# Pacing of the indirect row scatters into the expert slots and of the indirect gathers in the combine stage

A Trainium2 kernel in raw Bass, reviewed for correctness before it was run.

## The reference

~~~python
import numpy as np
import jax
import jax.numpy as jnp
def _softmax(x, axis=-1):
    return jax.nn.softmax(x, axis=axis)
def _gelu(x):
    return jax.nn.gelu(x, approximate=True)
def _silu(x):
    return jax.nn.silu(x)
def _sigmoid(x):
    return jax.nn.sigmoid(x)
def _layernorm(x, axis=-1, eps=1e-05):
    m = jnp.mean(x, axis=axis, keepdims=True)
    v = jnp.var(x, axis=axis, keepdims=True)
    return (x - m) / jnp.sqrt(v + eps)
def _scatter_add(tgt, idx, src, axis=0):
    return tgt.at[idx].add(src)
def _segment_sum(src, seg, n):
    return jax.ops.segment_sum(src, seg, n)
kernel_name = 'mk_seq_postln_d1_jaxref_r4_f3a9bd'
def setup_inputs(seed: int=0):
    np.random.seed(seed)
    _w = jnp.asarray
    def _L0_attn_setup():
        import jax, jax.numpy as jnp
        import numpy as np
        B, L, D = (2, 512, 256)
        H = 16
        DH = D // H
        def rope_tables(seq_len, dim):
            inv_freq = 1.0 / 10000.0 ** (jnp.arange(0, dim, 2, dtype=jnp.float32) / dim)
            t = jnp.arange(seq_len, dtype=jnp.float32)
            freqs = jnp.outer(t, inv_freq)
            emb = jnp.concatenate([freqs, freqs], -1)
            return (jnp.cos(emb), jnp.sin(emb))
        def rotate_half(x):
            x1, x2 = (x[..., :x.shape[-1] // 2], x[..., x.shape[-1] // 2:])
            return jnp.concatenate([-x2, x1], axis=-1)
        key = jax.random.key(seed)
        k1, k2, k3 = jax.random.split(key, 3)
        x = jax.random.normal(k1, (B, L, D), dtype=jnp.float32)
        Wqkv = jax.random.normal(k2, (D, 3 * D), dtype=jnp.float32) / np.sqrt(D)
        Wo = jax.random.normal(k3, (D, D), dtype=jnp.float32) / np.sqrt(D)
        return {'x': x, 'Wqkv': Wqkv, 'Wo': Wo}
    _L0_attn_in = _L0_attn_setup()
    def _L0_ffn_setup():
        import jax, jax.numpy as jnp
        import numpy as np
        D, H, O, E, TOPK = (256, 1024, 256, 8, 2)
        B, S = (4, 256)
        key = jax.random.key(seed)
        ks = jax.random.split(key, 12)
        std = 0.02
        return {'hidden_states': jax.random.normal(ks[0], (B, S, D), dtype=jnp.float32), 'norm_weight': jnp.ones((D,), dtype=jnp.float32), 'router_w': jax.random.normal(ks[1], (E, D), dtype=jnp.float32) * std, 'sw1': jax.random.normal(ks[2], (D, H), dtype=jnp.float32) * (1.0 / np.sqrt(D)), 'sb1': jnp.zeros((H,), dtype=jnp.float32), 'sw2': jax.random.normal(ks[3], (H, O), dtype=jnp.float32) * (1.0 / np.sqrt(H)), 'sb2': jnp.zeros((O,), dtype=jnp.float32), 'ew1': jax.random.normal(ks[4], (E, D, H), dtype=jnp.float32) * (1.0 / np.sqrt(D)), 'eb1': jnp.zeros((E, H), dtype=jnp.float32), 'ew2': jax.random.normal(ks[5], (E, H, O), dtype=jnp.float32) * (1.0 / np.sqrt(H)), 'eb2': jnp.zeros((E, O), dtype=jnp.float32)}
    _L0_ffn_in = _L0_ffn_setup()
    _d = {'L0_attn_x': _L0_attn_in['x'], 'L0_attn_Wqkv': _L0_attn_in['Wqkv'], 'L0_attn_Wo': _L0_attn_in['Wo'], 'L0_ffn_norm_weight': _L0_ffn_in['norm_weight'], 'L0_ffn_router_w': _L0_ffn_in['router_w'], 'L0_ffn_sw1': _L0_ffn_in['sw1'], 'L0_ffn_sb1': _L0_ffn_in['sb1'], 'L0_ffn_sw2': _L0_ffn_in['sw2'], 'L0_ffn_sb2': _L0_ffn_in['sb2'], 'L0_ffn_ew1': _L0_ffn_in['ew1'], 'L0_ffn_eb1': _L0_ffn_in['eb1'], 'L0_ffn_ew2': _L0_ffn_in['ew2'], 'L0_ffn_eb2': _L0_ffn_in['eb2']}
    _x0 = _d['L0_attn_x']
    _d['L0_attn_x'] = jax.random.normal(jax.random.fold_in(jax.random.key(seed), 1), (8, 512, 256), dtype=_x0.dtype)
    del _x0
    return _d
def reference(L0_attn_x, L0_attn_Wqkv, L0_attn_Wo, L0_ffn_norm_weight, L0_ffn_router_w, L0_ffn_sw1, L0_ffn_sb1, L0_ffn_sw2, L0_ffn_sb2, L0_ffn_ew1, L0_ffn_eb1, L0_ffn_ew2, L0_ffn_eb2):
    def _L0_attn_ref(x, Wqkv, Wo):
        import jax, jax.numpy as jnp
        import numpy as np
        B, L, D = (2, 512, 256)
        H = 16
        DH = D // H
        def rope_tables(seq_len, dim):
            inv_freq = 1.0 / 10000.0 ** (jnp.arange(0, dim, 2, dtype=jnp.float32) / dim)
            t = jnp.arange(seq_len, dtype=jnp.float32)
            freqs = jnp.outer(t, inv_freq)
            emb = jnp.concatenate([freqs, freqs], -1)
            return (jnp.cos(emb), jnp.sin(emb))
        def rotate_half(x):
            x1, x2 = (x[..., :x.shape[-1] // 2], x[..., x.shape[-1] // 2:])
            return jnp.concatenate([-x2, x1], axis=-1)
        b, l, d = x.shape
        qkv = (x @ Wqkv).reshape(b, l, 3, H, DH)
        q, k, v = (qkv[:, :, 0], qkv[:, :, 1], qkv[:, :, 2])
        cos, sin = rope_tables(l, DH)
        cos = cos[:, None, :]
        sin = sin[:, None, :]
        q = q * cos + rotate_half(q) * sin
        k = k * cos + rotate_half(k) * sin
        scale = DH ** (-0.5)
        scores = jnp.einsum('bqhd,bkhd->bhqk', q, k) * scale
        attn = jax.nn.softmax(scores, axis=-1)
        out = jnp.einsum('bhqk,bkhd->bqhd', attn, v)
        out = out.reshape(b, l, d)
        return out @ Wo
    def _L0_ffn_ref(hidden_states, norm_weight, router_w, sw1, sb1, sw2, sb2, ew1, eb1, ew2, eb2):
        import jax, jax.numpy as jnp
        import numpy as np
        D, H, O, E, TOPK = (256, 1024, 256, 8, 2)
        B, S = (4, 256)
        b, s, d = hidden_states.shape
        var = jnp.mean(jnp.square(hidden_states), axis=-1, keepdims=True)
        normed = hidden_states * jax.lax.rsqrt(var + 1e-08) * norm_weight
        shared = jnp.maximum(normed @ sw1 + sb1, 0.0) @ sw2 + sb2
        flat = normed.reshape(-1, d)
        T = flat.shape[0]
        probs = jax.nn.sigmoid(flat @ router_w.T)
        scores, idx = jax.lax.top_k(probs, TOPK)
        w = scores / (jnp.sum(scores, axis=-1, keepdims=True) + 1e-06)
        comb = jnp.zeros((T, E), dtype=flat.dtype)
        comb = comb.at[jnp.arange(T)[:, None], idx].add(w)
        h = jnp.maximum(jnp.einsum('td,edh->teh', flat, ew1) + eb1[None, :, :], 0.0)
        eo = jnp.einsum('teh,eho->teo', h, ew2) + eb2[None, :, :]
        routed = jnp.einsum('teo,te->to', eo, comb)
        return shared + routed.reshape(b, s, -1)
    x = L0_attn_x
    x = _layernorm(x + _L0_attn_ref(x, L0_attn_Wqkv, L0_attn_Wo), axis=-1)
    x = _layernorm(x + _L0_ffn_ref(x, L0_ffn_norm_weight, L0_ffn_router_w, L0_ffn_sw1, L0_ffn_sb1, L0_ffn_sw2, L0_ffn_sb2, L0_ffn_ew1, L0_ffn_eb1, L0_ffn_ew2, L0_ffn_eb2), axis=-1)
    return x
_drawn_inputs = setup_inputs
def setup_inputs(seed=0):
    import zlib
    import numpy as np
    out = dict(_drawn_inputs(seed))
    spreads = {'L0_ffn_norm_weight': (1.0, 0.2),
     'L0_ffn_sb1': (0.0, 0.1),
     'L0_ffn_sb2': (0.0, 0.1),
     'L0_ffn_eb1': (0.0, 0.1),
     'L0_ffn_eb2': (0.0, 0.1)}
    factors = {}
    for name, (base, spread) in spreads.items():
        noise = np.random.default_rng([zlib.crc32(name.encode()), seed]).standard_normal(out[name].shape)
        drawn = base * np.exp(spread * noise) if base else spread * noise
        out[name] = jnp.asarray(drawn.astype(out[name].dtype))
    for name, factor in factors.items():
        out[name] = (out[name] * factor).astype(out[name].dtype)
    return out
~~~

## The kernel before

This version passed the check below.

Parts that the change does not touch are left out, as marked.

~~~python
from contextlib import ExitStack
import concourse.bass as bass
from concourse import mybir
import numpy as np
F32 = mybir.dt.float32
F32R = mybir.dt.float32r
BF16 = mybir.dt.bfloat16
U32 = mybir.dt.uint32
I32 = mybir.dt.int32
ALU = mybir.AluOpType
ACT = mybir.ActivationFunctionType
AX_X = mybir.AxisListType.X
P = 128
class Steps:
    def __init__(self, nc, ctx, tag):
        self.nc, self.ctx, self.tag = nc, ctx, tag
    def sb(self, name, shape, dt):
        return self.ctx.enter_context(self.nc.sbuf_tensor(f"{self.tag}_{name}", shape, dt))
    def ps(self, name, shape, dt):
        return self.ctx.enter_context(self.nc.psum_tensor(f"{self.tag}_{name}", shape, dt))
    def sem(self, name):
        return self.ctx.enter_context(self.nc.semaphore(f"{self.tag}_{name}"))
def attention(nc, xT, Wqkv, rope_cos, rope_sin, attn_out, slots_x, norm):
    D, T = xT.shape
    DH, L = rope_cos.shape[2], P * rope_cos.shape[1]
    H = D // DH
    B = T // L
    NT = L // P
    DC = D // P
    G = 4
    HG = H // G
    U = G * NT
    NG = B * HG
    TERMS = 6
    KR = TERMS * DH
    SCALE = float(DH) ** -0.5
    A_LEAD = U + 4
    BODY = 2 * HG
    FIRST = 1
    PASSES = (NG - FIRST - 1) // BODY
    HEAD, TAIL = FIRST, FIRST + PASSES * BODY
    QK_LEAD, V_LEAD = 6, 4
    T_LEAD = A_LEAD + 8
    PROJECT_QK, ROPE, COPY_OUT, TURN_OUT, NORM_OUT = (1, 2), (2, 3, 4), 4, 8, (8, 9)
    PROJECT_V, COPY_V, SPLIT_MAX, TURN_MAX, COPY_MAX = 12, 12, 12, (13, 15), (14, U)
    PIECE_1, PIECE_2, SPREAD, SPLIT_X = 7, 13, 0, 14
    ADD_PV = 2
    RING = 4
    PR = 8
    assert NT == HG and NG % BODY == 0 and U == 16
    Q_PIECES, K_PIECES = (1, 1, 1, 2, 2, 3), (1, 2, 3, 1, 2, 1)
    assert len(Q_PIECES) == len(K_PIECES) == TERMS
    with ExitStack() as ctx:
# ... lines 54 to 67 left out
        V = a.sb("V", [P, 2, NT, H, 32], F32)
# ... lines 69 to 80 left out
        A_BANK = [0, 1, 2] * 5 + [1]
# ... lines 82 to 216 left out
        def _(pe):
# ... lines 218 to 282 left out
            def project(tile, c, it, value):
# ... lines 284 to 288 left out
                o, cols = (psX[:, 0:D], slice(2 * D, 3 * D)) if value else (psX[:, :], slice(0, 2 * D))
                rows = slice(t * P, (t + 1) * P)
                pe.matmul(o, xh[:, b % 2, c, rows], wh[:, c, cols], start=(c == 0), stop=False)
                pe.matmul(o, xh[:, b % 2, c, rows], wl[:, c, cols], start=False, stop=False)
                m = pe.matmul(o, xl[:, b % 2, c, rows], wh[:, c, cols], start=False, stop=(c == DC - 1))
                if c == DC - 1:
                    m.then_inc(s_vmm if value else s_qmm, 1)
# ... lines 296 to 375 left out
        def _(dve):
            LINKS = 4
# ... lines 378 to 477 left out
EARLY_BLOCKS = 10
# ... lines 479 to 487 left out
def norm_and_route(nc, x, attn, Wo, norm_w, router_wT, sw1, sb1c, sw2, sb2, rows, given, m):
    T, D = attn.shape
    DC, NT = D // P, given.NT
    E = router_wT.shape[1]
    NB = T // (NT * P)
    TILES = NB * NT
    SWP = DC * sw1.shape[1] // 512
    SPLIT_FROM = 6
    with ExitStack() as ctx:
# ... lines 497 to 558 left out
        def _(pool):
# ... lines 560 to 570 left out
            for i in range(TILES):
                pool.wait_ge(s_x1, i + 1)
                pool.tensor_tensor(rows[:, i, :], m.acc[:, i, :], nw[:, :], ALU.mult).then_inc(s_xw, 1)
                if SPLIT_FROM - 5 <= i < SPLIT_FROM - 5 + 4 * SWP and (i - SPLIT_FROM + 5) % 2 == 0:
                    q = (i - SPLIT_FROM + 5) // 2
# ... lines 576 to 580 left out
        SLOTS = TILES + 8
# ... lines 582 to 584 left out
        def _(pe):
            pe.wait_ge(s_id, 2)
            for slot in range(SLOTS):
# ... lines 588 to 609 left out
                if norm is not None:
# ... lines 611 to 614 left out
                    for c in range(DC):
                        ins = pe.transpose(psN[i % 2][:, c * P:(c + 1) * P], rows[:, i, c * P:(c + 1) * P], ident[:, :])
                    ins.then_inc(s_ntr, 1)
                if route is not None:
# ... lines 619 to 629 left out
        def _(act):
            act.wait_ge(s_id, 4)
            for slot in range(SLOTS):
# ... lines 633 to 651 left out
                if scale is not None:
                    i = scale
                    act.wait_ge(s_irms, i + 1)
                    act.wait_ge(s_xw, i + 1)
                    act.activation(rows[:, i, :], rows[:, i, :], ACT.Identity, scale=sd[:, i % 4, 3:4]).then_inc(s_row, 1)
                if norm is not None:
                    i = norm
# ... lines 659 to 715 left out
class Shared:
# ... lines 717 to 749 left out
        for h in range(first, last or self.HC):
            n.wait(pe, self.relu_done, self.HC, h - 3)
            ps, cols = self.psU[h % 4][:, 0:self.BL], slice(h * P, (h + 1) * P)
            for c in range(self.DC):
                pe.matmul(ps, hi[:, c, cols], self.xh[:, x, c, :], start=(c == 0), stop=False)
                pe.matmul(ps, hi[:, c, cols], self.xl[:, x, c, :], start=False, stop=False)
                ins = pe.matmul(ps, lo[:, c, cols], self.xh[:, x, c, :], start=False, stop=(c == self.DC - 1))
            ins.then_inc(self.up_done, 1)
    def relu(self, act, n, h, rounded=True):
        n.wait(act, self.up_done, self.HC, h + 1)
        n.wait(act, self.lo_ready, self.HC, h - 3)
        src = self.psU[h % 4][:, 0:self.BL]
        ins = act.activation(self.h32[:, h % 4, :], src, ACT.Relu, bias=self.m.sb1[:, h:h + 1])
        if rounded:
            ins = act.activation(self.hidden_of(n)[0][:, h, :], src, ACT.Relu, bias=self.m.sb1[:, h:h + 1])
        ins.then_inc(self.relu_done, 1)
    def hidden_hi(self, dve, n, h, before):
        n.wait(dve, self.relu_done, self.HC, h + 1)
        dve.tensor_copy(self.hidden_of(n)[0][:, h, :], self.h32[:, h % 4, :]).then_inc(self.hi_ready, 1)
        n.wait(dve, self.hi_ready, self.HC // 2, h // 2 + 1 - before * self.HC // 2)
    def hidden_lo(self, eng, n, h):
        n.wait(eng, self.relu_done, self.HC, h + 1)
        hh, hl = self.hidden_of(n)
        eng.tensor_tensor(hl[:, h, :], self.h32[:, h % 4, :], hh[:, h, :].bitcast(F32),
                          ALU.subtract).then_inc(self.lo_ready, 1)
    def down(self, pe, n, part=0, parts=1):
        hi, lo = self.m.sw2_hi, self.m.sw2_lo
        hh, hl = self.hidden_of(n)
        steps = 2 * self.HC // parts
        if part == 0:
            n.wait(pe, self.added, 1, -1)
        for step in range(part * steps, (part + 1) * steps):
            r, h = divmod(step, self.HC)
            if r == 0:
                n.wait(pe, self.lo_ready, self.HC, h + 1)
            ps, rows = self.psD[n.parity][:, r, :], slice(r * P, (r + 1) * P)
            pe.matmul(ps, hh[:, h, rows], hi[:, h, :], start=(h == 0), stop=False)
            pe.matmul(ps, hh[:, h, rows], lo[:, h, :], start=False, stop=False)
            ins = pe.matmul(ps, hl[:, h, rows], hi[:, h, :], start=False, stop=(h == self.HC - 1))
        if part == parts - 1:
            ins.then_inc(self.down_done, 1)
    def add(self, dve, n):
        n.wait(dve, self.down_done, 1, 1)
        acc = self.m.acc[:, bass.ds(n.n * 2 + self.first, 2), :]
        dve.tensor_tensor(acc, self.psD[n.parity][:, :, :], acc, ALU.add).then_inc(self.added, 1)
def shared_and_dispatch(nc, tri, marks, slots_x, rows, weights, m):
    TILES, E = m.logits.shape[1], m.logits.shape[2]
    NB = m.early_blocks
    RANK_AFTER = 1
    POOLED = 2
    LT = m.list_tile
    NL = m.tile_expert.shape[1]
    MOST = TILES * P // LT
    with ExitStack() as ctx:
        a = Steps(nc, ctx, "shr")
        trs = a.sb("trs", [P, P], F32)
        ones = a.sb("ones", [P, P], F32)
        mk = a.sb("mk", [P, marks.shape[1]], F32)
        prb = a.sb("prb", [P, TILES, E], F32)
        key = a.sb("key", [P, TILES, E], F32)
        oh = a.sb("oh", [P, 2, TILES, E], F32)
        both = a.sb("both", [P, TILES, E], F32)
        top = a.sb("top", [P, 2, TILES], F32)
        kt = a.sb("kt", [P, TILES], F32)
        den = a.sb("den", [P, TILES], F32)
        tot = a.sb("tot", [P, E, TILES], F32)
        cum = a.sb("cum", [P, E, TILES], F32)
        over = a.sb("over", [P, E, MOST], F32)
        nb = a.sb("nb", [P, E], F32)
        cb = a.sb("cb", [P, E], F32)
        base = a.sb("base", [P, E], F32)
        pos = a.sb("pos", [P, TILES, E], F32)
        spot = a.sb("spot", [P, 2, TILES], F32)
        past = a.sb("past", [P, NL, E], F32)
        tef = a.sb("tef", [P, NL], F32)
        shared = Shared(a, m, 0)
        psR = a.ps("psR", [P, 512], F32)
        psC = a.ps("psC", [P, 512], F32)
        s_k = a.sem("constants")
        s_sig = a.sem("probabilities")
        s_both = a.sem("experts_marked")
        s_rank = a.sem("ranks")
        s_bias = a.sem("bias_added")
        s_slot = a.sem("slots")
        s_tile = a.sem("tile_experts")
        s_sc = a.sem("rows_scattered")
        s_dve = a.sem("vector_chain")
        rev = mk[:, 0:E]
        thr = mk[:, E:E + MOST]
        idx = mk[:, E + MOST:E + MOST + NL]
        first = mk[:, E + MOST + NL:E + MOST + NL + TILES]
        assert marks.shape[1] == E + MOST + NL + TILES
        block = ctx.enter_context(nc.Block())
        @block.sync
        def _(sp):
            sp.dma_start(mk[:, :], marks).then_inc(s_k, 16)
            sp.dma_start(trs[:, :], tri).then_inc(s_k, 16)
            sp.wait_ge(s_tile, 1)
            weights.load_first(sp, m)
        def run(eng, blocks):
            for n in range(POOLED):
                blocks(Nth(n))
            with eng.Fori(1, NB // 2 - 1) as it:
                for k in range(2):
                    blocks(Nth(k, it))
            for n in range(NB - 2, NB):
                blocks(Nth(n))
        @block.tensor
        def _(pe):
            def do(n):
                shared.up(pe, n)
                if n.is_number(RANK_AFTER):
                    pe.wait_ge(s_both, 1)
                    pe.wait_ge(s_k, 32)
                    flat = both[:, :, :].rearrange("p t e -> p (t e)")
                    pe.matmul(psR[:, 0:TILES * E], trs[:, :], flat, start=True, stop=True)
                    pe.matmul(psC[:, 0:TILES * E], ones[:, :], flat, start=True, stop=True).then_inc(s_rank, 1)
                shared.down(pe, n)
            run(pe, do)
        @block.scalar
        def _(act):
            def do(n):
                for h in range(shared.HC):
                    shared.relu(act, n, h, rounded=h % 2 == 0 or n.is_number(0) or n.is_number(1))
                if not n.is_number(NB - 1):
                    shared.rows_hi(act, n.next())
            shared.rows_hi(act, Nth(0))
            act.activation(prb[:, :, :], m.logits[:, :, :], ACT.Sigmoid).then_inc(s_sig, 1)
            run(act, do)
        @block.vector
        def _(dve):
            done = [0]
            def link(ins):
                ins.then_inc(s_dve, 1)
                done[0] += 1
                dve.wait_ge(s_dve, done[0])
            def over_experts(v):
                return v.unsqueeze(2).to_broadcast([P, TILES, E])
            def over_tiles(v):
                return v.unsqueeze(1).to_broadcast([P, TILES, E])
            def pick(k):
                link(dve.reduce_max(top[:, k, :], prb[:, :, :], AX_X))
                link(dve.tensor_tensor(key[:, :, :], prb[:, :, :], over_experts(top[:, k, :]), ALU.is_equal))
                link(dve.tensor_tensor(key[:, :, :], key[:, :, :], over_tiles(rev), ALU.mult))
                link(dve.reduce_max(kt[:, :], key[:, :, :], AX_X))
                link(dve.tensor_tensor(oh[:, k, :, :], key[:, :, :], over_experts(kt[:, :]), ALU.is_equal))
            def choose():
                dve.wait_ge(s_k, 32)
                dve.wait_ge(s_sig, 1)
                link(dve.memset(ones[:, :], 1.0))
                pick(0)
                link(dve.scalar_tensor_tensor(prb[:, :, :].rearrange("p t e -> p (t e)"), oh[:, 0, :, :].rearrange("p t e -> p (t e)"),
                                              -2.0, prb[:, :, :].rearrange("p t e -> p (t e)"), ALU.mult, ALU.add))
                pick(1)
                dve.tensor_tensor(both[:, :, :], oh[:, 0, :, :], oh[:, 1, :, :], ALU.add).then_inc(s_both, 1)
                link(dve.tensor_tensor(den[:, :], top[:, 0, :], top[:, 1, :], ALU.add))
                link(dve.tensor_scalar(den[:, :], den[:, :], 1e-6, None, ALU.add))
                link(dve.reciprocal(den[:, :], den[:, :]))
                link(dve.tensor_tensor(m.gate[:, :, :], top[:, :, :], den[:, :].unsqueeze(1).to_broadcast([P, 2, TILES]), ALU.mult))
            def place():
                dve.wait_ge(s_rank, 1)
                link(dve.tensor_copy(tot[:, :, :], psC[:, 0:TILES * E].rearrange("p (t e) -> p e t", e=E)))
                for e in range(E):
                    link(dve.tensor_tensor_scan(cum[:, e, :], first, tot[:, e, :], 0.0, ALU.mult, ALU.add))
                link(dve.tensor_tensor(over[:, :, :], cum[:, :, TILES - 1:TILES].to_broadcast([P, E, MOST]),
                                       thr.unsqueeze(1).to_broadcast([P, E, MOST]), ALU.is_gt))
                link(dve.reduce_sum(nb[:, :], over[:, :, :], AX_X))
                link(dve.tensor_tensor_scan(cb[:, :], first[:, 0:E], nb[:, :], 0.0, ALU.mult, ALU.add))
                link(dve.tensor_tensor(base[:, :], cb[:, :], nb[:, :], ALU.subtract))
                link(dve.tensor_scalar(base[:, :], base[:, :], float(LT), None, ALU.mult))
                link(dve.tensor_tensor(cum[:, :, :], cum[:, :, :], tot[:, :, :], ALU.subtract))
                link(dve.tensor_tensor(pos[:, :, :], psR[:, 0:TILES * E].rearrange("p (t e) -> p t e", e=E),
                                       cum[:, :, :].rearrange("p e t -> p t e"), ALU.add))
                link(dve.tensor_tensor(pos[:, :, :], pos[:, :, :], over_tiles(base[:, :]), ALU.add))
                for k in range(2):
                    link(dve.tensor_tensor(key[:, :, :], pos[:, :, :], oh[:, k, :, :], ALU.mult))
                    link(dve.reduce_sum(spot[:, k, :], key[:, :, :], AX_X))
                dve.tensor_copy(m.slot[:, :, :], spot[:, :, :]).then_inc(s_slot, 1)
                link(dve.tensor_tensor(past[:, :, :], idx.unsqueeze(2).to_broadcast([P, NL, E]),
                                       cb[:, :].unsqueeze(1).to_broadcast([P, NL, E]), ALU.is_ge))
                link(dve.reduce_sum(tef[:, :], past[:, :, :], AX_X))
                link(dve.tensor_scalar(tef[:, :], tef[:, :], float(E - 1), None, ALU.min))
                dve.tensor_copy(m.tile_expert[:, :], tef[:, :]).then_inc(s_tile, 1)
            def add_bias(n, j):
                n.wait(dve, shared.added, 1, -1 if j == 0 else 0)
                some = m.acc[:, bass.ds(n.n * 4 + (2 * j - 8), 2), :]
                dve.tensor_tensor(some, some, m.sb2[:, :].unsqueeze(1).to_broadcast([P, 2, m.sb2.shape[1]]), ALU.add).then_inc(s_bias, 1)
            def do(n):
                for h in range(shared.HC):
                    if h % 2 == 1:
                        shared.hidden_hi(dve, n, h, POOLED)
                    shared.hidden_lo(dve, n, h)
                if not n.is_number(NB - 1):
                    shared.rows_lo(dve, n.next())
                add_bias(n, 0)
                n.wait(dve, s_bias, 2, -3)
                shared.add(dve, n.before())
                add_bias(n, 1)
            assert 2 * (NB - 2) == TILES // 2
            shared.rows_lo(dve, Nth(0))
            choose()
            shared.rows_lo(dve, Nth(1))
            shared.rows_lo(dve, Nth(2))
            shared.add(dve, Nth(0))
            place()
            with dve.Fori(1, NB // 2 - 1) as it:
                for k in range(2):
                    do(Nth(k, it))
            for n in range(NB - 2, NB):
                do(Nth(n))
            dve.wait_ge(s_bias, 2 * (NB - 2))
            shared.add(dve, Nth(NB - 1))
        @block.gpsimd
        def _(pool):
            for n in range(POOLED):
                for h in range(shared.HC):
                    shared.hidden_lo(pool, Nth(n), h)
            pool.wait_ge(s_slot, 1)
            for i in range(TILES):
                for k in range(2):
                    pool.indirect_dma_start(slots_x, bass.IndirectOffsetOnAxis(ap=m.slot[:, k, i:i + 1], axis=0),
                                            rows[:, i, :], None).then_inc(s_sc, 16)
            pool.wait_ge(s_sc, 16 * 2 * TILES)
class ExpertWeights:
    def __init__(self, nc, ctx, ew1, eb1c, ew2, eb2):
        a = Steps(nc, ctx, "ew")
        E, D, HID = ew1.shape
        self.last = E - 1
        self.w1 = [a.sb("w1_0", [P, D // P, HID], F32)]
        self.w2 = [a.sb("w2_0", [P, HID // P, D], F32)]
        self.b1 = a.sb("b1", [P, 2, HID // P], F32)
        self.b2 = a.sb("b2", [P, 2, D], F32)
        self.s_w1 = [a.sem(f"w1_loaded{i}") for i in range(2)]
        self.s_w2 = [a.sem(f"w2_loaded{i}") for i in range(2)]
        self.s_b1 = [a.sem(f"b1_loaded{i}") for i in range(2)]
        self.s_b2 = [a.sem(f"b2_loaded{i}") for i in range(2)]
        self.sources = ew1, eb1c, ew2, eb2
    def add_second(self, a):
        for w in (self.w1, self.w2):
            w.append(a.sb(f"w{len(w)}_{w[0].shape[1]}", [P, w[0].shape[1], w[0].shape[2]], F32))
    def load_w1(self, sp, k, e):
        src = self.sources[0]
        sp.dma_start(self.w1[k][:, :, :], src[bass.ds(e, 1)].rearrange("o (c p) h -> p (o c) h", p=P)).then_inc(self.s_w1[k], 16)
    def load_b1(self, sp, k, e):
        sp.dma_start(self.b1[:, k, :], self.sources[1][bass.ds(e, 1)].rearrange("o p h -> p (o h)")).then_inc(self.s_b1[k], 16)
    def load_w2(self, sp, k, e):
        src = self.sources[2]
        sp.dma_start(self.w2[k][:, :, :], src[bass.ds(e, 1)].rearrange("o (c p) d -> p (o c) d", p=P)).then_inc(self.s_w2[k], 16)
    def load_b2(self, sp, k, e):
        sp.dma_start(self.b2[:, k, :], self.sources[3][bass.ds(e, 1), :].to_broadcast([P, self.b2.shape[2]])).then_inc(self.s_b2[k], 16)
    def load_first(self, sp, m):
        e = sp.value_load(m.tile_expert[0:1, 0:1], min_val=0, max_val=self.last)
        for load in (self.load_w1, self.load_b1, self.load_w2, self.load_b2):
            load(sp, 0, e)
def experts(nc, slots_x, weights, slots_y, m):
    w1, w2, b1, b2 = weights.w1, weights.w2, weights.b1, weights.b2
    s_w1, s_w2, s_b1, s_b2 = weights.s_w1, weights.s_w2, weights.s_b1, weights.s_b2
    D, HID = slots_x.shape[1], w1[0].shape[2]
    DC, HC = D // P, HID // P
    LT = m.list_tile
    NL = m.tile_expert.shape[1]
    RT = LT // P
    WP = HC // 2
    assert NL % 2 == 1 and RT * D == 512 and DC * LT == 512
    with ExitStack() as ctx:
        a = Steps(nc, ctx, "exp")
        weights.add_second(a)
        ident = a.sb("ident", [P, P], F32)
        w1h = a.sb("w1h", [P, DC, HID], F32R)
        w1l = a.sb("w1l", [P, DC, HID], F32R)
        w2h = a.sb("w2h", [P, HC, D], F32R)
        w2l = a.sb("w2l", [P, HC, D], F32R)
        xs = a.sb("xs", [P, 2, RT, D], F32)
        xh = a.sb("xh", [P, 2, DC, LT], F32R)
        xl = a.sb("xl", [P, 2, DC, LT], F32R)
        hh = a.sb("hh", [P, HC, LT], F32R)
        hl = a.sb("hl", [P, HC, LT], F32R)
        ys = a.sb("ys", [P, 2, RT, D], F32)
        psT = a.ps("psT", [P, DC, LT], F32)
        psU = [a.ps(f"psU{i}", [P, 2, LT], F32) for i in range(WP)]
        psD = [a.ps(f"psD{i}", [P, RT, D], F32) for i in range(2)]
        s_id = a.sem("identity")
        s_x = [a.sem(f"rows_loaded{i}") for i in range(2)]
        s_tr = a.sem("rows_turned")
        s_xh, s_xl = a.sem("rows_hi"), a.sem("rows_lo")
        s_w1h, s_w1l = a.sem("w1_hi"), a.sem("w1_lo")
        s_w2h, s_w2l = a.sem("w2_hi"), a.sem("w2_lo")
        s_up = a.sem("up")
        s_rel = a.sem("relu")
        s_hh, s_hl = a.sem("hidden_hi"), a.sem("hidden_lo")
        s_dn = a.sem("down")
        s_y = a.sem("outputs")
        s_st = [a.sem(f"stored{i}") for i in range(2)]
        x_tile = slots_x.rearrange("(n r p) d -> n p r d", r=RT, p=P)
        y_tile = slots_y.rearrange("(n r p) d -> n p r d", r=RT, p=P)
        def w1_piece(t, q):
            return t[:, :, q * 2 * P:(q + 1) * 2 * P]
        def w2_piece(t, q):
            return t[:, 2 * q:2 * q + 2, :]
        class Tile:
            def __init__(self, n, it=None):
                self.n, self.it = n, it
                self.k = n % 2
                self.j = n if it is None else n + it * 2
            def plus(self, d):
                return Tile(self.n + d, self.it)
            def exists(self):
                return self.it is not None or 0 <= self.n < NL
# ... lines 1058 to 1109 left out
        LOOP = (3, NL - 2)
# ... lines 1111 to 1136 left out
        def _(pe):
# ... lines 1138 to 1145 left out
            def down(t, h):
# ... lines 1147 to 1151 left out
                for r in range(RT):
                    ps, rows = psD[t.k][:, r, :], slice(r * P, (r + 1) * P)
                    pe.matmul(ps, hh[:, h, rows], w2h[:, h, :], start=(h == 0 and r == 0), stop=False, skip_group_check=True)
                    pe.matmul(ps, hh[:, h, rows], w2l[:, h, :], start=False, stop=False, skip_group_check=True)
                    ins = pe.matmul(ps, hl[:, h, rows], w2h[:, h, :], start=False, stop=(h == HC - 1), skip_group_check=True)
                if h == HC - 1:
                    ins.then_inc(s_dn, 1)
# ... lines 1159 to 1207 left out
                for q in range(WP):
                    if up.exists():
                        relu(up, q)
                    if q == 1 and ahead.exists():
                        rows_hi(ahead)
                    if ahead.exists():
                        w1_hi(ahead, q)
                    if up.exists():
                        w2_hi(up, q)
            rows_hi(Tile(0))
            for q in range(WP):
                w1_hi(Tile(0), q)
            periods(act, period)
        @block.vector
        def _(dve):
            def rows_lo(t):
                t.wait(dve, s_xh, 1, 1)
                dve.tensor_tensor(xl[:, t.k], psT[:, :, :], xh[:, t.k].bitcast(F32), ALU.subtract).then_inc(s_xl, 1)
            def w1_lo(t, q):
                t.wait(dve, s_w1h, WP, q + 1)
                dve.tensor_tensor(w1_piece(w1l, q), w1_piece(w1[t.k], q), w1_piece(w1h, q).bitcast(F32),
                                  ALU.subtract).then_inc(s_w1l, 1)
            def hidden_hi(t, q):
                t.wait(dve, s_rel, HC, 2 * q + 2)
                dve.tensor_copy(hh[:, 2 * q:2 * q + 2, :], psU[q][:, :, :]).then_inc(s_hh, 1)
            def hidden_lo(t, q):
                t.wait(dve, s_hh, WP, q + 1)
                dve.tensor_tensor(hl[:, 2 * q:2 * q + 2, :], psU[q][:, :, :], hh[:, 2 * q:2 * q + 2, :].bitcast(F32),
                                  ALU.subtract).then_inc(s_hl, 1)
            def output(t):
                t.wait_pair(dve, s_b2, 16, 1)
                t.wait_pair(dve, s_st, 16, 0)
                t.wait(dve, s_dn, 1, 1)
                dve.tensor_tensor(ys[:, t.k], psD[t.k][:, :, :], b2[:, t.k, :].unsqueeze(1).to_broadcast([P, RT, D]),
                                  ALU.add).then_inc(s_y, 1)
            def period(t):
                was, up, ahead = t.plus(-1), t.plus(1), t.plus(2)
                for q in range(WP):
                    if up.exists():
                        hidden_hi(up, q)
                    if q == 0 and was.exists():
                        output(was)
                    if q >= 1 and ahead.exists():
                        w1_lo(ahead, q - 1)
                    if up.exists():
                        hidden_lo(up, q)
                    if q == 1 and ahead.exists():
                        rows_lo(ahead)
                if ahead.exists():
                    w1_lo(ahead, WP - 1)
            rows_lo(Tile(0))
            for q in range(WP):
                w1_lo(Tile(0), q)
            periods(dve, period)
            output(Tile(NL - 1))
def combine(nc, slots_y, out, m):
    T, D = out.shape
    TILES = T // P
    R, RG = 8, 8
    NB = TILES // 2 - m.early_blocks
    with ExitStack() as ctx:
        a = Steps(nc, ctx, "out")
        g = a.sb("g", [P, RG, 2, D], F32)
        y = a.sb("y", [P, R, D], F32)
        o = a.sb("o", [P, R, D], F32)
        st = a.sb("st", [P, R, 6], F32)
        mv = a.sb("mv", [P, R, 2], F32)
        sd = a.sb("sd", [P, R, 3], F32)
        shared = Shared(a, m, 2 * m.early_blocks, buffers=2)
        eps = a.sb("eps", [P, 1], F32)
        s_g = [a.sem(f"gathered{i}") for i in range(RG)]
        s_eps = a.sem("eps_set")
        s_var = a.sem("variance")
        s_sd = a.sem("deviation")
        s_nm = a.sem("mean_scaled")
        s_o = a.sem("normed")
        s_y = a.sem("summed")
        s_st = [a.sem(f"stored{i}") for i in range(R)]
        s_dve = a.sem("vector_chain")
        block = ctx.enter_context(nc.Block())
        @block.gpsimd
        def _(pool):
            for i in range(TILES):
                if i >= RG:
                    pool.wait_ge(s_y, i - RG + 1)
                for k in range(2):
                    pool.indirect_dma_start(g[:, i % RG, k, :], None, slots_y,
                                            bass.IndirectOffsetOnAxis(ap=m.slot[:, k, i:i + 1], axis=0)).then_inc(s_g[i % RG], 16)
        @block.vector
        def _(dve):
            done = [0]
            def link(ins):
                ins.then_inc(s_dve, 1)
                done[0] += 1
                dve.wait_ge(s_dve, done[0])
            dve.memset(eps[:, :], 1e-5).then_inc(s_eps, 1)
            shared.rows_lo(dve, Nth(0))
            for slot in range(TILES + 2):
                if slot < TILES:
                    i, r = slot, slot % R
                    dve.wait_ge(s_g[i % RG], 32 * (i // RG + 1))
                    if i >= R:
                        dve.wait_ge(s_o, i - R + 1)
                    if i >= shared.first:
                        Nth((i - shared.first) // 2).wait(dve, shared.added, 1, 1)
                    link(dve.scalar_tensor_tensor(y[:, r, :], g[:, i % RG, 0, :], m.gate[:, 0, i:i + 1], m.acc[:, i, :], ALU.mult, ALU.add))
                    dve.scalar_tensor_tensor(y[:, r, :], g[:, i % RG, 1, :], m.gate[:, 1, i:i + 1], y[:, r, :], ALU.mult, ALU.add).then_inc(s_y, 1)
                    dve.wait_ge(s_y, i + 1)
                    link(dve.bn_stats(st[:, r, :], y[:, r, :]))
                    dve.bn_aggr(mv[:, r, :], st[:, r, :]).then_inc(s_var, 1)
                if slot >= 2:
                    j = slot - 2
                    r = j % R
                    dve.wait_ge(s_sd, j + 1)
                    link(dve.reciprocal(sd[:, r, 1:2], sd[:, r, 0:1]))
                    dve.scalar_tensor_tensor(sd[:, r, 2:3], mv[:, r, 0:1], -1.0, sd[:, r, 1:2], ALU.mult, ALU.mult).then_inc(s_nm, 1)
                n, h = divmod(2 * (slot - 1), shared.HC)
                if 0 <= n < NB:
                    shared.hidden_lo(dve, Nth(n), h)
                    shared.hidden_lo(dve, Nth(n), h + 1)
                if h == 2 and 0 <= n and n + 1 < NB:
                    shared.rows_lo(dve, Nth(n + 1))
                if h == 0 and 2 <= n <= NB + 1:
                    shared.add(dve, Nth(n - 2))
        @block.tensor
        def _(pe):
            for n in range(NB + 1):
                for part in range(4):
                    if n < NB:
                        shared.up(pe, Nth(n), 2 * part, 2 * part + 2)
                    if n >= 1:
                        shared.down(pe, Nth(n - 1), part, 4)
        @block.scalar
        def _(act):
            shared.rows_hi(act, Nth(0))
            act.wait_ge(s_eps, 1)
            for slot in range(TILES + 3):
                n, h = divmod(2 * slot, shared.HC)
                if n < NB:
                    shared.relu(act, Nth(n), h)
                    shared.relu(act, Nth(n), h + 1)
                if h == 2 and n + 1 < NB:
                    shared.rows_hi(act, Nth(n + 1))
                if 1 <= slot <= TILES:
                    i = slot - 1
                    act.wait_ge(s_var, i + 1)
                    act.activation(sd[:, i % R, 0:1], mv[:, i % R, 1:2], ACT.Sqrt, bias=eps[:, 0:1]).then_inc(s_sd, 1)
                if slot >= 3:
                    j = slot - 3
                    r = j % R
                    act.wait_ge(s_nm, j + 1)
                    if j >= R:
                        act.wait_ge(s_st[r], 16 * (j // R))
                    act.activation(o[:, r, :], y[:, r, :], ACT.Identity, bias=sd[:, r, 2:3], scale=sd[:, r, 1:2]).then_inc(s_o, 1)
        @block.sync
        def _(sp):
            for i in range(TILES):
                sp.wait_ge(s_o, i + 1)
                sp.dma_start(out[i * P:(i + 1) * P, :], o[:, i % R, :]).then_inc(s_st[i % R], 16)
            for r in range(R):
                sp.wait_ge(s_st[r], 16 * (TILES // R))
class Carried:
    def __init__(self, nc, ctx, acc, T, D, E, HID, list_tile):
        a = Steps(nc, ctx, "all")
        n = T // P
        self.list_tile = list_tile
        lists = (2 * T + E * (list_tile - 1)) // list_tile
        self.early_blocks = EARLY_BLOCKS
        self.acc = acc
        self.rowsT = a.sb("rowsT", [P, D // P, T], F32)
        self.sw_hi = [a.sb(f"sw{i + 1}_hi", [P, D // P * HID // 512, 512], F32R) for i in range(2)]
# ... lines 1379 to 1396 left out
def layer(nc, x, xT, Wqkv, rope_cos, rope_sin, Wo, norm_w, router_wT, sw1, sb1c, sw2, sb2,
          ew1, eb1c, ew2, eb2, tri, marks, out):
    T, D = x.shape
    E = ew1.shape[0]
    LT = 256
    slots = (2 * T + E * (LT - 1)) // LT * LT
    attn = nc.dram_tensor("attn_rows", (T, D), F32, kind="Internal").ap()
    slots_x = nc.dram_tensor("slots_x", (slots, D), F32, kind="Internal").ap()
    slots_y = nc.dram_tensor("slots_y", (slots, D), F32, kind="Internal").ap()
    with ExitStack() as ctx:
# ... lines 1407 to 1410 left out
        with nc.sbuf_tensor("all_rows", [P, T // P, D], F32) as rows:
            norm_and_route(nc, x, attn, Wo, norm_w, router_wT, sw1, sb1c, sw2, sb2, rows, given, m)
            shared_and_dispatch(nc, tri, marks, slots_x, rows, weights, m)
        experts(nc, slots_x, weights, slots_y, m)
        combine(nc, slots_y, out, m)
def kernel(L0_attn_x, L0_attn_Wqkv, L0_attn_Wo, L0_ffn_norm_weight, L0_ffn_router_w, L0_ffn_sw1, L0_ffn_sb1,
# ... lines 1417 to 1420 left out
    B, L, D = x.shape
    T = B * L
    x2 = np.ascontiguousarray(x.reshape(T, D))
    E, _, HID = L0_ffn_ew1.shape
    DH, LT = 16, 256
# ... lines 1426 to 1458 left out
    args = [nc.dram_tensor(n, v.shape, mybir.dt.from_np(v.dtype), kind="ExternalInput").ap() for n, v in arrays.items()]
    out = nc.dram_tensor("out", (T, D), F32, kind="ExternalOutput").ap()
# ... lines 1461 to 1464 left out
~~~

## The change

The change bounds how many indirect DMAs the Pool queue has outstanding. In the dispatch stage the scatters of normalised rows into `slots_x` get one semaphore per choice `k`, and each scatter waits for the previous one of the same choice, so at most two are in flight. In the combine stage the gathers for tile `i` wait until the gathers of tile `i - 2` have landed, so at most two tiles of gathers are outstanding while the eight-slot ring stays as it was. The data moved and the arithmetic are unchanged.

~~~diff
--- before.py
+++ after.py
@@ -831,9 +831,9 @@
         s_rank = a.sem("ranks")
         s_bias = a.sem("bias_added")
         s_slot = a.sem("slots")
         s_tile = a.sem("tile_experts")
-        s_sc = a.sem("rows_scattered")
+        s_sc = [a.sem(f"rows_scattered{i}") for i in range(2)]
         s_dve = a.sem("vector_chain")
         rev = mk[:, 0:E]
         thr = mk[:, E:E + MOST]
         idx = mk[:, E + MOST:E + MOST + NL]
@@ -966,11 +966,14 @@
                     shared.hidden_lo(pool, Nth(n), h)
             pool.wait_ge(s_slot, 1)
             for i in range(TILES):
                 for k in range(2):
+                    if i >= 1:
+                        pool.wait_ge(s_sc[k], 16 * i)
                     pool.indirect_dma_start(slots_x, bass.IndirectOffsetOnAxis(ap=m.slot[:, k, i:i + 1], axis=0),
-                                            rows[:, i, :], None).then_inc(s_sc, 16)
-            pool.wait_ge(s_sc, 16 * 2 * TILES)
+                                            rows[:, i, :], None).then_inc(s_sc[k], 16)
+            for k in range(2):
+                pool.wait_ge(s_sc[k], 16 * TILES)
 class ExpertWeights:
     def __init__(self, nc, ctx, ew1, eb1c, ew2, eb2):
         a = Steps(nc, ctx, "ew")
         E, D, HID = ew1.shape
@@ -1289,8 +1292,10 @@
         def _(pool):
             for i in range(TILES):
                 if i >= RG:
                     pool.wait_ge(s_y, i - RG + 1)
+                if i >= 2:
+                    pool.wait_ge(s_g[(i - 2) % RG], 32 * ((i - 2) // RG + 1))
                 for k in range(2):
                     pool.indirect_dma_start(g[:, i % RG, k, :], None, slots_y,
                                             bass.IndirectOffsetOnAxis(ap=m.slot[:, k, i:i + 1], axis=0)).then_inc(s_g[i % RG], 16)
         @block.vector
~~~

## The check

The check is the build for the chip, then a run in the instruction-level simulator with its race detector on. The run must end, and the outputs must be finite and agree with the reference within bounds. The ways it can end:

A. it passes
B. a data race: two accesses to the same memory (SBUF, PSUM or DRAM) that nothing orders, a PSUM bank conflict among them
C. a semaphore race: a wait that different increments can meet, or an increment or clear that is not ordered with a wait and can change what the wait sees
D. deadlock or hang: instructions wait on each other for ever, whether the build finds the cycle, the simulator stops, or the run times out
E. NaN or inf turns up in an output or on the way
F. wrong values: finite, but they differ from the reference by more than the check allows
G. a read of memory that was never written or still holds another tile's data, or an access out of bounds
H. the build refuses the kernel: no space, an operand or instruction that the hardware rules do not allow, or a check of the builder such as low-precision accumulation
I. the chip stops the program with an error

## The review, before the run

Sizes: x is (8, 512, 256), so T = 4096 and `TILES` = 32. The dispatch stage issues 64 scatters and the combine stage 64 gathers, all from Pool.

**Scatter counts.** `s_sc[k]` receives 16 from each scatter of choice k. Before scatter (i, k), Pool runs `pool.wait_ge(s_sc[k], 16 * i)` when `i >= 1`.
- By then exactly i scatters of that choice have been issued, worth 16·i in all. The wait is reachable and means that every one of them has landed.
- At i = 1 it needs 16, from scatter (0, k). At i = 31 it needs 496, from tiles 0 to 30. No wait asks for an increment that Pool has yet to issue.
- Only one DMA per semaphore is in flight, so no partial count from a later DMA can satisfy a wait. The Trainium skill's DMA page ("DMA: Bandwidth & Descriptors") asks for one semaphore per in-flight slot, and the new form meets that.

**Scatter tail.** The old single wait for 1024 becomes `pool.wait_ge(s_sc[k], 16 * TILES)` for both k, which is 512 each. Together these cover all 64 scatters. `rows` is released after this stage and `experts` reads `slots_x`, and this drain, which comes before both, is complete. The whole of `shared_and_dispatch` is visible and no other engine names `s_sc`, so no use of the old scalar semaphore is left.

**Gather counts.** For tile i, two gathers add 32 to `s_g[i % RG]`, with RG = 8. The new wait is on `s_g[(i - 2) % RG]` for `32 * ((i - 2) // RG + 1)`.
- i = 2: `s_g[0]` ≥ 32, from tile 0.
- i = 9: `s_g[7]` ≥ 32, from tile 7.
- i = 10: `s_g[0]` ≥ 64, from tiles 0 and 8.
- i = 31: `s_g[5]` ≥ 128, from tiles 5, 13, 21 and 29.

Each threshold equals the total issued so far on that semaphore. The next increment on it comes from tile i + 6, later in Pool's own order. Two DMAs share a semaphore within a tile, but only the full 32 is ever awaited. The Vector wait `32 * (i // RG + 1)` follows the same rule and is unchanged.

**Deadlock.** Both new waits depend only on DMAs that Pool issued earlier, and those depend on no later instruction. The older `pool.wait_ge(s_y, i - RG + 1)` needs Vector to finish tile i − 8, whose gathers were issued eight trips before. Vector's waits on `s_o` and `shared.added` do not depend on Pool being further ahead than before. No cycle appears.

**Data races.** The change only adds order. A `g` slot is still reused only after `s_y` shows that both Vector reads of it are done. Scatters k = 0 and k = 1 may still overlap, as all 64 could before. `m.slot` is still guarded by `pool.wait_ge(s_slot, 1)`.

**Resources.** One more semaphore is allocated in the dispatch stage. That stage holds about ten of its own, plus those of `Shared`, eight for the expert weights and eight of `NormInputs`, below the 256 on the core, of which some are reserved. The names `rows_scattered0` and `rows_scattered1` are distinct. No SBUF, PSUM, shape or dtype changes.

**Pool control flow.** The new waits sit in unrolled Python loops, not inside a `Fori`, so their literal counts are right on every trip. Pool's `hidden_lo` work for the two early blocks comes first and is untouched.

**Numerics and initialisation.** The same rows reach the same slots and the same arithmetic follows. The state of unfilled slots in `slots_x` is as in the version that passed.

**Least trusted place.** The gather wait deserves the least trust, because it uses a shifted ring index on a semaphore that Vector also waits on. The numbers above close it. What remains is the shift in semaphore numbering from the extra allocation, whose reuse across stages is not shown; every scatter increment is drained before the block ends.

A 94%, B 1%, C 2%, D 1%, E 0.3%, F 0.5%, G 0.4%, H 0.6%, I 0.2%.
Forecast: A.

## The result

The version passed the check. It also gave the right result on a Trainium2 chip.

## An earlier try

An earlier version of this change failed with a semaphore race:

~~~text
SemaphoreRace: Pool (I-9068) waits for semaphore $194 shr_rows_scattered >= 16, which can be met by Pool (I-9062) (incremented it to 16) and also by Pool (I-9065) (incremented it to 32): on hardware the wait may pass after either.
~~~

From that version to this one:

~~~diff
--- before.py
+++ after.py
@@ -826,19 +826,19 @@
         psR = a.ps("psR", [P, 512], F32)
         psC = a.ps("psC", [P, 512], F32)
         s_k = a.sem("constants")
         s_sig = a.sem("probabilities")
         s_both = a.sem("experts_marked")
         s_rank = a.sem("ranks")
         s_bias = a.sem("bias_added")
         s_slot = a.sem("slots")
         s_tile = a.sem("tile_experts")
-        s_sc = a.sem("rows_scattered")
+        s_sc = [a.sem(f"rows_scattered{i}") for i in range(2)]
         s_dve = a.sem("vector_chain")
         rev = mk[:, 0:E]
         thr = mk[:, E:E + MOST]
         idx = mk[:, E + MOST:E + MOST + NL]
         first = mk[:, E + MOST + NL:E + MOST + NL + TILES]
         assert marks.shape[1] == E + MOST + NL + TILES
         block = ctx.enter_context(nc.Block())
         @block.sync
         def _(sp):
@@ -961,23 +961,24 @@
             shared.add(dve, Nth(NB - 1))
         @block.gpsimd
         def _(pool):
             for n in range(POOLED):
                 for h in range(shared.HC):
                     shared.hidden_lo(pool, Nth(n), h)
             pool.wait_ge(s_slot, 1)
             for i in range(TILES):
                 for k in range(2):
-                    if 2 * i + k >= 2:
-                        pool.wait_ge(s_sc, 16 * (2 * i + k - 1))
+                    if i >= 1:
+                        pool.wait_ge(s_sc[k], 16 * i)
                     pool.indirect_dma_start(slots_x, bass.IndirectOffsetOnAxis(ap=m.slot[:, k, i:i + 1], axis=0),
-                                            rows[:, i, :], None).then_inc(s_sc, 16)
-            pool.wait_ge(s_sc, 16 * 2 * TILES)
+                                            rows[:, i, :], None).then_inc(s_sc[k], 16)
+            for k in range(2):
+                pool.wait_ge(s_sc[k], 16 * TILES)
 class ExpertWeights:
     def __init__(self, nc, ctx, ew1, eb1c, ew2, eb2):
         a = Steps(nc, ctx, "ew")
         E, D, HID = ew1.shape
         self.last = E - 1
         self.w1 = [a.sb("w1_0", [P, D // P, HID], F32)]
         self.w2 = [a.sb("w2_0", [P, HID // P, D], F32)]
         self.b1 = a.sb("b1", [P, 2, HID // P], F32)
         self.b2 = a.sb("b2", [P, 2, D], F32)
~~~

## Which parts matter

Each of these was run through the same check:

- the change without its part at lines 1293 to 1293 (from `for k in range(2):`) of the kernel before: passed the check

## Why

**Scatters: one semaphore per choice.** This place decides the case. Pool issues 64 scatters (`TILES` = 32, two choices). Before scatter (i, k) with i ≥ 1 it runs `pool.wait_ge(s_sc[k], 16 * i)`. At that point exactly i scatters of choice k have been issued, so `s_sc[k]` can reach 16·i at most. The wait therefore has one meaning: all of them have landed. At i = 1 it needs 16 from one scatter, and at i = 31 it needs 496 from 31.

**What the slip does.** The earlier try shows it. It kept one `s_sc` and waited for `16 * (2 * i + k - 1)` when `2 * i + k >= 2`. The first such wait is at i = 1, k = 0, and it asks for 16. Two scatters precede it, (0, 0) and (0, 1), so 32 may already be on the way. No other wait on `s_sc` asks for 16, so this is the reported one. The tool said it "can be met by Pool (I-9062) (incremented it to 16) and also by Pool (I-9065) (incremented it to 32)".

The threshold was one DMA short of the total issued, and nothing orders the two completions. The diff from that version to this one touches only the scatter semaphores and their waits. After it the check passed, so the split, with the thresholds that go with it, is what cured the race.

**Depth.** The split keeps two scatters in flight. When (i, 0) is issued, only (i − 1, 1) may still be outstanding. When (i, 1) is issued, only (i, 0) may be.

**Tail.** `pool.wait_ge(s_sc[k], 16 * TILES)` for both k needs 512 on each semaphore, and each receives 32 · 16 = 512. This drains the reads of `rows` and the writes of `slots_x` before `experts`. If only `s_sc[0]` were awaited, the last scatter of choice 1 could still be in flight right after that wait (not run).

**No hang.** Each wait stands in Pool's order after every scatter it counts. With `16 * (i + 1)` the waiter would stand before the scatter (i, k) that must meet it, on the same queue, and Pool would stop for good (not run).

**Gathers.** Two gathers per tile add 32 to `s_g[i % RG]`. The new wait asks for `32 * ((i - 2) // RG + 1)` on the semaphore of tile i − 2, which is the whole amount issued on it so far. At i = 10 that is 64, from tiles 0 and 8. The next increment on that semaphore comes from tile i + 6, later in Pool's order. A wait for only the first half of a tile's 32 would repeat the earlier try's pattern, since either gather could meet it (not run).

The check also passed with this wait left out. Reuse of a `g` slot is guarded by `pool.wait_ge(s_y, i - RG + 1)`, which was there before. The gather wait is pacing only, and correctness under the check does not rest on it.

**What is not settled.** The kernel before had neither of the new waits and passed, so neither is needed for the check. No run shows whether the limits change speed. By the code, the earlier try's race need not have spoiled data, because its tail wait still asked for all 1024. That version's output is not shown.

## On a chip

This version gave the right result on a Trainium2 chip, so for this kernel the pass is confirmed there. The Trainium skill's page "DMA: Bandwidth & Descriptors" says a DMA's semaphore climbs as up to 16 engines finish independently, so a threshold below the total issued on the semaphore can be met by a mixture of two DMAs in flight; the waits here avoid that by the counts in the code. Nothing shown tells what the pacing does to speed on the chip.

## The review in hindsight

The forecast was right. The deciding step was "Only one DMA per semaphore is in flight, so no partial count from a later DMA can satisfy a wait." That is exactly the property the earlier try lacked and the split supplied. The gather step "Each threshold equals the total issued so far on that semaphore" applied the same test and closed the second place.

The runs do not settle the ranking. The review said "The gather wait deserves the least trust". The check passes with or without that wait, which shows that it is not needed, not that it could not have been written wrong. The scatter semaphore is where the earlier try broke: folding the two choices into one semaphore with a lagging threshold is enough to fail the check. Both places have the same margin: each threshold equals the total issued on its semaphore.

## What to carry to other kernels

When a change limits how many DMAs are in flight, compare each wait's threshold with the total that may have been issued on that semaphore by then. If the threshold is lower, a later DMA may help meet it, and the check can report a semaphore race, as it did for the earlier try. Give each in-flight slot its own semaphore and wait for everything issued on it, as the split by `k` does here. Then confirm that the final drain covers every one of the new semaphores.
